# A change to a kernel

A Trainium2 kernel in raw Bass. Each change is traced through the code before it is run; then its result is given, and at the end why.

## The reference

~~~python
import numpy as np
import jax
import jax.numpy as jnp
def _softmax(x, axis=-1):
    return jax.nn.softmax(x, axis=axis)
def _gelu(x):
    return jax.nn.gelu(x, approximate=True)
def _silu(x):
    return jax.nn.silu(x)
def _sigmoid(x):
    return jax.nn.sigmoid(x)
def _layernorm(x, axis=-1, eps=1e-05):
    m = jnp.mean(x, axis=axis, keepdims=True)
    v = jnp.var(x, axis=axis, keepdims=True)
    return (x - m) / jnp.sqrt(v + eps)
def _scatter_add(tgt, idx, src, axis=0):
    return tgt.at[idx].add(src)
def _segment_sum(src, seg, n):
    return jax.ops.segment_sum(src, seg, n)
kernel_name = 'mk_sandwich_d1_jaxref_r4_2ba063'
def setup_inputs(seed: int=0):
    np.random.seed(seed)
    _w = jnp.asarray
    def _L0_attn_setup():
        import jax, jax.numpy as jnp
        import numpy as np
        N_HEAD = 16
        PAGE_SIZE = 64
        ROPE_THETA = 10000.0
        def _rope_tables(T, D, dtype):
            inv = 1.0 / ROPE_THETA ** (np.arange(0, D, 2, dtype=np.float32) / D)
            ang = np.outer(np.arange(T, dtype=np.float32), inv)
            return (jnp.asarray(np.cos(ang), dtype), jnp.asarray(np.sin(ang), dtype))
        def _apply_rope(x, cos, sin):
            x1 = x[..., 0::2]
            x2 = x[..., 1::2]
            c = cos[None, :, None, :]
            s = sin[None, :, None, :]
            out = jnp.stack([x1 * c - x2 * s, x1 * s + x2 * c], axis=-1)
            return out.reshape(x.shape)
        key = jax.random.key(seed)
        ks = jax.random.split(key, 6)
        B, T, E = (2, 512, 256)
        L = E // 2
        sc = lambda fan: 1.0 / np.sqrt(fan)
        return {'x': jax.random.normal(ks[0], (B, T, E), jnp.float32), 'wq': jax.random.normal(ks[1], (E, E), jnp.float32) * sc(E), 'w_down': jax.random.normal(ks[2], (E, L), jnp.float32) * sc(E), 'wk_up': jax.random.normal(ks[3], (L, E), jnp.float32) * sc(L), 'wv_up': jax.random.normal(ks[4], (L, E), jnp.float32) * sc(L), 'wo': jax.random.normal(ks[5], (E, E), jnp.float32) * sc(E)}
    _L0_attn_in = _L0_attn_setup()
    def _L0_ffn_setup():
        import jax, jax.numpy as jnp
        import numpy as np
        D_IN, D_HID = (256, 1024)
        def _ternary(key, shape):
            return jax.random.randint(key, shape, -1, 2).astype(jnp.float32)
        def _tlin(x, w, s):
            return jnp.einsum('bsi,oi->bso', x, w) * s
        key = jax.random.key(seed)
        ks = jax.random.split(key, 12)
        inv = lambda fan: 1.0 / np.sqrt(fan).astype(np.float32)
        return {'x': jax.random.normal(ks[0], (4, 512, D_IN), dtype=jnp.float32), 'w1_w': _ternary(ks[1], (D_HID, D_IN)), 'w1_s': jax.random.uniform(ks[2], (D_HID,), dtype=jnp.float32) * inv(D_IN), 'w2_w': _ternary(ks[3], (D_HID, D_IN)), 'w2_s': jax.random.uniform(ks[4], (D_HID,), dtype=jnp.float32) * inv(D_IN), 'h1_w': _ternary(ks[5], (D_HID, D_HID)), 'h1_s': jax.random.uniform(ks[6], (D_HID,), dtype=jnp.float32) * inv(D_HID), 'h2_w': _ternary(ks[7], (D_HID, D_HID)), 'h2_s': jax.random.uniform(ks[8], (D_HID,), dtype=jnp.float32) * inv(D_HID), 'w3_w': _ternary(ks[9], (D_IN, D_HID)), 'w3_s': jax.random.uniform(ks[10], (D_IN,), dtype=jnp.float32) * inv(D_HID)}
    _L0_ffn_in = _L0_ffn_setup()
    _d = {'L0_attn_x': _L0_attn_in['x'], 'L0_attn_wq': _L0_attn_in['wq'], 'L0_attn_w_down': _L0_attn_in['w_down'], 'L0_attn_wk_up': _L0_attn_in['wk_up'], 'L0_attn_wv_up': _L0_attn_in['wv_up'], 'L0_attn_wo': _L0_attn_in['wo'], 'L0_ffn_w1_w': _L0_ffn_in['w1_w'], 'L0_ffn_w1_s': _L0_ffn_in['w1_s'], 'L0_ffn_w2_w': _L0_ffn_in['w2_w'], 'L0_ffn_w2_s': _L0_ffn_in['w2_s'], 'L0_ffn_h1_w': _L0_ffn_in['h1_w'], 'L0_ffn_h1_s': _L0_ffn_in['h1_s'], 'L0_ffn_h2_w': _L0_ffn_in['h2_w'], 'L0_ffn_h2_s': _L0_ffn_in['h2_s'], 'L0_ffn_w3_w': _L0_ffn_in['w3_w'], 'L0_ffn_w3_s': _L0_ffn_in['w3_s']}
    _x0 = _d['L0_attn_x']
    _d['L0_attn_x'] = jax.random.normal(jax.random.fold_in(jax.random.key(seed), 1), (16, 512, 256), dtype=_x0.dtype)
    del _x0
    return _d
def reference(L0_attn_x, L0_attn_wq, L0_attn_w_down, L0_attn_wk_up, L0_attn_wv_up, L0_attn_wo, L0_ffn_w1_w, L0_ffn_w1_s, L0_ffn_w2_w, L0_ffn_w2_s, L0_ffn_h1_w, L0_ffn_h1_s, L0_ffn_h2_w, L0_ffn_h2_s, L0_ffn_w3_w, L0_ffn_w3_s):
    def _L0_attn_ref(x, wq, w_down, wk_up, wv_up, wo):
        import jax, jax.numpy as jnp
        import numpy as np
        N_HEAD = 16
        PAGE_SIZE = 64
        ROPE_THETA = 10000.0
        def _rope_tables(T, D, dtype):
            inv = 1.0 / ROPE_THETA ** (np.arange(0, D, 2, dtype=np.float32) / D)
            ang = np.outer(np.arange(T, dtype=np.float32), inv)
            return (jnp.asarray(np.cos(ang), dtype), jnp.asarray(np.sin(ang), dtype))
        def _apply_rope(x, cos, sin):
            x1 = x[..., 0::2]
            x2 = x[..., 1::2]
            c = cos[None, :, None, :]
            s = sin[None, :, None, :]
            out = jnp.stack([x1 * c - x2 * s, x1 * s + x2 * c], axis=-1)
            return out.reshape(x.shape)
        B, T, E = x.shape
        H = N_HEAD
        D = E // H
        q = (x @ wq).reshape(B, T, H, D)
        lat = x @ w_down
        k = (lat @ wk_up).reshape(B, T, H, D)
        v = (lat @ wv_up).reshape(B, T, H, D)
        cos, sin = _rope_tables(T, D, x.dtype)
        q = _apply_rope(q, cos, sin)
        k = _apply_rope(k, cos, sin)
        scale = 1.0 / jnp.sqrt(jnp.asarray(D, x.dtype))
        scores = jnp.einsum('bqhd,bkhd->bhqk', q, k) * scale
        pages = jnp.arange(T) // PAGE_SIZE
        allowed = pages[None, :] <= pages[:, None]
        scores = jnp.where(allowed[None, None], scores, jnp.finfo(scores.dtype).min)
        attn = jax.nn.softmax(scores, axis=-1)
        out = jnp.einsum('bhqk,bkhd->bqhd', attn, v).reshape(B, T, E)
        return out @ wo
    def _L0_ffn_ref(x, w1_w, w1_s, w2_w, w2_s, h1_w, h1_s, h2_w, h2_s, w3_w, w3_s):
        import jax, jax.numpy as jnp
        import numpy as np
        D_IN, D_HID = (256, 1024)
        def _ternary(key, shape):
            return jax.random.randint(key, shape, -1, 2).astype(jnp.float32)
        def _tlin(x, w, s):
            return jnp.einsum('bsi,oi->bso', x, w) * s
        h = jax.nn.silu(_tlin(x, w1_w, w1_s)) * _tlin(x, w2_w, w2_s)
        h = jax.nn.gelu(_tlin(h, h1_w, h1_s), approximate=False)
        h = jax.nn.gelu(_tlin(h, h2_w, h2_s), approximate=False)
        return _tlin(h, w3_w, w3_s)
    x = L0_attn_x
    x = x + _layernorm(_L0_attn_ref(_layernorm(x, axis=-1), L0_attn_wq, L0_attn_w_down, L0_attn_wk_up, L0_attn_wv_up, L0_attn_wo), axis=-1)
    x = x + _layernorm(_L0_ffn_ref(_layernorm(x, axis=-1), L0_ffn_w1_w, L0_ffn_w1_s, L0_ffn_w2_w, L0_ffn_w2_s, L0_ffn_h1_w, L0_ffn_h1_s, L0_ffn_h2_w, L0_ffn_h2_s, L0_ffn_w3_w, L0_ffn_w3_s), axis=-1)
    return x
_drawn_inputs = setup_inputs
def setup_inputs(seed=0):
    import zlib
    import numpy as np
    out = dict(_drawn_inputs(seed))
    spreads = {}
    factors = {}
    for name, (base, spread) in spreads.items():
        noise = np.random.default_rng([zlib.crc32(name.encode()), seed]).standard_normal(out[name].shape)
        drawn = base * np.exp(spread * noise) if base else spread * noise
        out[name] = jnp.asarray(drawn.astype(out[name].dtype))
    for name, factor in factors.items():
        out[name] = (out[name] * factor).astype(out[name].dtype)
    return out
~~~

## The kernel

This version passes the check below. Parts that the changes do not touch are left out, as marked.

~~~python
from contextlib import ExitStack
import numpy as np
import concourse.bass as bass
from concourse import mybir
F32 = mybir.dt.float32
BF16 = mybir.dt.bfloat16
ALU = mybir.AluOpType
ACT = mybir.ActivationFunctionType
AX = mybir.AxisListType
P = 128
B, T, E = 16, 512, 256
L = E // 2
H, D = 16, 16
F = 1024
PAGE = 64
TT = T // P
KE = E // P
KF = F // P
HG = 4
NG = H // HG
VW = D + 1
COL = 32
EPS = 1e-5
SCALE = float(D) ** -0.5
MASKED = -1e30
ROWS_QK = 7 * D
ROW_MASK = ROWS_QK
ROW_MAX = ROW_MASK + TT
Q_STACK = ((0, 0, 1), (0, 1, 1), (0, 2, 1), (1, 3, 1), (1, 4, 1), (1, 5, 1), (2, 6, 1))
K_STACK = ((0, 0, 3), (0, 3, 3), (0, 6, 1))
STACKS = 16 * (len(Q_STACK) + len(K_STACK))
WEIGHT_LOADS = 11
LN = TT + 7
STEPS = NG * TT
def program(nc, x, wq, wd, wk, wv, wo, w1, s1, w2, s2, h1, sh1, h2, sh2, w3, s3,
            cos, sin, qconst, kconst, ident, identb, out):
    scratch = nc.dram_tensor("qk_parts", [2, 3, 2, P, T], BF16).ap()
    max_scratch = nc.dram_tensor("max_parts", [3 * H, T], BF16).ap()
    with ExitStack() as ctx:
        def sb(name, shape, dt=F32):
            return ctx.enter_context(nc.sbuf_tensor(name, shape, dt))
        def sem(name):
            return ctx.enter_context(nc.semaphore(name))
        w1_sb, w2_sb = sb("w1_sb", [P, KE, F]), sb("w2_sb", [P, KE, F])
        h1_sb, h2_sb = sb("h1_sb", [P, KF, F]), sb("h2_sb", [P, KF, F])
        w3_sb = sb("w3_sb", [P, KF, E])
# ... lines 47 to 50 left out
        s_sb = sb("s_sb", [P, 4, KF])
        s3_sb = sb("s3_sb", [P, E])
# ... lines 53 to 61 left out
        on = sb("on", [P, TT, E])
        x1n, x1o = sb("x1n", [P, TT, E]), sb("x1o", [P, TT, E])
        turned = sb("turned", [P, KE, T])
        hid_a, hid_b = sb("hid_a", [P, KF, T]), sb("hid_b", [P, KF, T])
        probs = hid_b[:, :, :].rearrange("p (s h) t -> p s h t", s=2)
        tmp = sb("tmp", [P, 2, T])
        xt = hid_a[:, 0:TT * E // T, :].rearrange("p a (b e) -> p (a b) e", e=E)
        og = rot[:, 1, 1, :]
        mt = parts[0:3 * H, 0, 0, :]
        xnT = rot[:, 0, :, :]
        latT = rot[:, 1, 0, :]
        stage = tmp[:, :, :].rearrange("p a (b e) -> p (a b) e", e=E)
        st = [sb(f"st{n}", [P, TT, 6]) for n in range(4)]
        mv = [sb(f"mv{n}", [P, 3, TT]) for n in range(4)]
        rs = [sb(f"rs{n}", [P, TT]) for n in range(4)]
        ps = ctx.enter_context(nc.psum_tensor("ps", [P, 8, T], F32))
        ps_mt = ps[:, 4, :].bitcast(BF16)[:, 0:T]
        weights_in, wffn_in, const_in, pool_const = (sem(n) for n in
                                                     ("weights_in", "wffn_in", "const_in", "pool_const"))
        sums_clear, max_out = sem("sums_clear"), sem("max_out")
        scratch_in = [sem(f"scratch_in{n}") for n in range(2)]
        x_in, xr_in, stack_in, mrow_in, out_done = (
            sem(n) for n in ("x_in", "xr_in", "stack_in", "mrow_in", "out_done"))
# ... lines 85 to 96 left out
        onT_ps, onT_sb, wo_ps, x2T_ps, x2T_sb = (
            sem(n) for n in ("onT_ps", "onT_sb", "wo_ps", "x2T_ps", "x2T_sb"))
        l1_ps, silu_done, g1_done, l2_ps, g2_done, l3_ps, g3_done, w3_ps, w3_used = (
            sem(n) for n in ("l1_ps", "silu_done", "g1_done", "l2_ps", "g2_done", "l3_ps", "g3_done",
                             "w3_ps", "w3_used"))
        def schedule(eng, steps):
            steps(None, None, 0)
            steps(0, None, 1)
            steps(1, 0, 2)
            with eng.Fori(2, B - 1) as i:
                steps(i, i - 1, i + 1)
            steps(B - 1, B - 2, None)
            steps(None, B - 1, None)
        def later(b):
            return not (isinstance(b, int) and b == 0)
        block = ctx.enter_context(nc.Block())
        @block.sync
        def _(sp):
            def load_weights():
# ... lines 116 to 122 left out
                for dst, src in ((id_sb, ident), (idb_sb, identb)):
                    sp.dma_start(dst[:], src).then_inc(weights_in, 16)
                for n, s in enumerate((s1, s2, sh1, sh2)):
                    sp.dma_start(s_sb[:, n, :], s).then_inc(wffn_in, 16)
                sp.dma_start(s3_sb[:], s3.to_broadcast([P, E])).then_inc(wffn_in, 16)
                for dst, src in ((w1_sb, w1), (w2_sb, w2), (h1_sb, h1), (h2_sb, h2), (w3_sb, w3)):
                    sp.dma_start(dst[:], src.rearrange("(k p) n -> p k n", p=P)).then_inc(wffn_in, 16)
            def batch(dram, b):
                return dram[bass.ds(b, 1)].rearrange("a (t p) e -> p (a t) e", p=P)
            def load_x(b, f):
                if f is not None and later(f):
                    sp.wait_ge(w3_ps, TT * f)
                elif later(b):
                    sp.wait_ge(xT_ps, b)
                sp.dma_start(xt, batch(x, b)).then_inc(x_in, 16)
# ... lines 138 to 163 left out
            def store(b):
                sp.wait_ge(out_ready, b + 1)
                sp.dma_start(batch(out, b), stage).then_inc(out_done, 16)
            def steps(a, f, p):
                if p is not None:
                    load_x(p, f)
                    if not later(p):
                        load_weights()
                if a is not None:
                    reload_x(a)
                if p is not None:
                    stacks(p)
                    max_rows(p)
                if f is not None:
                    store(f)
            schedule(sp, steps)
            sp.wait_ge(out_done, 16 * B)
        @block.gpsimd
        def _(pool):
            def inverse_deviation(n, b):
                pool.wait_ge(stats[n], LN * (b + 1))
                nc.gpsimd.tensor_tensor(rs[n][:], mv[n][:, 2, :], half[:], ALU.pow).then_inc(rstd[n], 1)
            def split_rest(b, n):
                s = n % 2
                pool.wait_ge(high_done, 4 * b + n + 1)
                nc.gpsimd.tensor_tensor(rot[:, s, 1, :], rot[:, s, 0, :], parts[:, s, 0, :],
                                        ALU.subtract).then_inc(rest_done, 1)
                pool.wait_ge(rest_done, 4 * b + n + 1)
                pool.wait_ge(mid_done, 4 * b + n + 1)
                nc.gpsimd.tensor_tensor(parts[:, s, 2, :], rot[:, s, 1, :], parts[:, s, 1, :],
                                        ALU.subtract).then_inc(parts_ready, 1)
            def steps(a, f, p):
                if p is not None:
                    inverse_deviation(0, p)
                if p is not None:
                    for n in range(4):
                        split_rest(p, n)
                if a is not None:
                    inverse_deviation(1, a)
                    inverse_deviation(2, a)
                if f is not None:
                    inverse_deviation(3, f)
# ... lines 206 to 210 left out
        def _(act):
# ... lines 212 to 238 left out
            def exps(b):
                for u in range(2 * STEPS):
# ... lines 241 to 248 left out
                    nc.scalar.activation(probs[:, g % 2, two, 0:n], ps[:, two, 0:n], ACT.Exp,
                                         scale=SCALE).then_inc(exp_done, 1)
            def evac_onT(b):
                act.wait_ge(onT_ps, b + 1)
                nc.scalar.copy(turned[:], ps[:, 4:6, :]).then_inc(onT_sb, 1)
            def evac_x2T(b):
                act.wait_ge(x2T_ps, b + 1)
                nc.scalar.copy(turned[:], ps[:, 4:6, :]).then_inc(x2T_sb, 1)
            def evac_mT(b):
                act.wait_ge(mT_ps, b + 1)
                if later(b):
                    act.wait_ge(mrow_in, 16 * b)
                nc.scalar.copy(mt, ps_mt[0:3 * H]).then_inc(mT_sb, 1)
            def silu(b, m):
                act.wait_ge(l1_ps, 8 * b + m + 1)
                if m < 2 and later(b):
                    act.wait_ge(out_done, 16 * b)
                elif m >= 2:
                    act.wait_ge(g1_done, 8 * b + m - 1)
                nc.scalar.activation(tmp[:, m % 2, :], ps[:, 2 * (m % 2), :], ACT.Silu,
                                     scale=s_sb[:, 0, m:m + 1]).then_inc(silu_done, 1)
            def gelu(b, m, ready, dst, n, done):
                act.wait_ge(ready, 8 * b + m + 1)
                nc.scalar.activation(dst[:, m, :], ps[:, m % 4, :], ACT.Gelu,
                                     scale=s_sb[:, n, m:m + 1]).then_inc(done, 1)
            def steps(a, f, p):
                if f is not None:
                    keep_x1(f)
                if a is not None:
                    exps(a)
                if p is not None:
                    evac_xT(p)
                    evac_lat(p)
                    evac_v(p)
                for m in range(KF):
                    if f is not None:
                        silu(f, m)
                    if p is not None and m % 2 == 1:
                        split_high(p, m // 2)
                if a is not None:
                    evac_onT(a)
                if f is not None:
                    for m in range(KF):
                        gelu(f, m, l2_ps, hid_b, 2, g2_done)
                if a is not None:
                    evac_x2T(a)
                if f is not None:
                    for m in range(KF):
                        gelu(f, m, l3_ps, hid_a, 3, g3_done)
                if p is not None:
                    evac_mT(p)
            act.wait_ge(wffn_in, 160)
            schedule(act, steps)
        @block.vector
        def _(dve):
# ... lines 304 to 319 left out
            def normalise(n, b, dst, tiles, done):
                dve.wait_ge(rstd[n], b + 1)
                for t in range(TT):
                    nc.vector.tensor_scalar(dst(t), tiles(t), mv[n][:, 0, t:t + 1], rs[n][:, t:t + 1],
                                            ALU.subtract, ALU.mult).then_inc(done, 1)
# ... lines 325 to 327 left out
                normalise(0, b, lambda t: xt[:, t, :], lambda t: xt[:, t, :], xn_ready)
            def heads_out(b):
                for g in range(NG):
                    dve.wait_ge(av_done, STEPS * b + TT * (g + 1))
                    if g or later(b):
                        dve.wait_ge(o_ps, NG * b + g)
                    nc.vector.tensor_copy(og, ps[:, 4, :]).then_inc(o_sb, 1)
                    dve.wait_ge(o_ps, NG * b + g + 1)
                    if g or later(b):
                        dve.wait_ge(on_done, NG * b + g)
                    heads = ps[:, 5, :].rearrange("p (t h c) -> p t h c", t=TT, c=COL)
                    nc.vector.reciprocal(rsum[:], heads[:, :, :, D]).then_inc(r_done, 1)
                    dve.wait_ge(r_done, NG * b + g + 1)
                    if g == 0 and later(b):
                        dve.wait_ge(x2T_ps, b)
                    nc.vector.tensor_tensor(
                        on[:, :, g * HG * D:(g + 1) * HG * D].rearrange("p t (h d) -> p t h d", d=D),
                        heads[:, :, :, 0:D], rsum[:].unsqueeze(3).to_broadcast([P, TT, HG, D]),
                        ALU.mult).then_inc(on_done, 1)
            def rotate(b, n):
# ... lines 348 to 353 left out
                first, second = ((cos_sb, sin_sb), (sin_sb, cos_sb))[n % 2]
                nc.vector.tensor_tensor(rot[:, s, 0, :], ps[:, bank, :], first[:], ALU.mult).then_inc(terms, 1)
                nc.vector.tensor_tensor(rot[:, s, 1, :], ps[:, bank + 1, :], second[:], ALU.mult).then_inc(terms, 1)
                dve.wait_ge(terms, 8 * b + 2 * n + 2)
                nc.vector.tensor_tensor(rot[:, s, 0, :], rot[:, s, 0, :], rot[:, s, 1, :],
                                        (ALU.subtract, ALU.add)[n % 2]).then_inc(rotated, 1)
            def gate(b, m):
                dve.wait_ge(silu_done, 8 * b + m + 1)
                nc.vector.scalar_tensor_tensor(out=hid_a[:, m, :], in0=ps[:, 2 * (m % 2) + 1, :],
                                               scalar=s_sb[:, 1, m:m + 1], in1=tmp[:, m % 2, :],
                                               op0=ALU.mult, op1=ALU.mult).then_inc(g1_done, 1)
            def attn_norms(b):
                dve.wait_ge(wo_ps, b + 1)
                proj = lambda t: ps[:, 6 + t // 2, (t % 2) * E:(t % 2 + 1) * E]
                mean_variance(1, b, proj)
                normalise(1, b, lambda t: on[:, t, :], proj, x1_part)
                dve.wait_ge(x1_part, TT * (b + 1))
                dve.wait_ge(xr_in, 16 * (b + 1))
                nc.vector.tensor_tensor(x1n[:], x1n[:], on[:], ALU.add).then_inc(x1_ready, 1)
                dve.wait_ge(x1_ready, b + 1)
                mean_variance(2, b, lambda t: x1n[:, t, :])
                normalise(2, b, lambda t: on[:, t, :], lambda t: x1n[:, t, :], xn2_ready)
            def head_max(b, h2, t):
                u = TT * h2 + t
                n = P * (t + 1)
                dve.wait_ge(mx_ps, 32 * b + u + 1)
                two = slice(4 + 2 * (u % 2), 6 + 2 * (u % 2))
                nc.vector.tensor_reduce(mx[:, t, 2 * h2:2 * h2 + 2], ps[:, two, 0:n], AX.X,
                                        ALU.max).then_inc(mx_used, 1)
            def split_max(b):
# ... lines 384 to 388 left out
                dve.wait_ge(msplit, 4 * b + 2)
                nc.vector.tensor_copy(ms[:, :, 1, :], mr[:]).then_inc(msplit, 1)
                dve.wait_ge(msplit, 4 * b + 3)
                nc.vector.tensor_tensor(ms[:, :, 2, :], mr[:], ms[:, :, 1, :], ALU.subtract).then_inc(msplit, 1)
            def ffn_norm(b):
                for t in range(TT):
                    dve.wait_ge(w3_ps, TT * b + t + 1)
                    nc.vector.tensor_tensor(stage[:, t, :], ps[:, t, 0:E], s3_sb[:], ALU.mult).then_inc(w3_used, 1)
                dve.wait_ge(w3_used, TT * (b + 1))
                mean_variance(3, b, lambda t: stage[:, t, :])
                normalise(3, b, lambda t: stage[:, t, :], lambda t: stage[:, t, :], y_done)
                dve.wait_ge(y_done, TT * (b + 1))
                dve.wait_ge(x1_kept, b + 1)
                nc.vector.tensor_tensor(stage, stage, x1o[:], ALU.add).then_inc(out_ready, 1)
            def steps(a, f, p):
                if p is not None:
                    norm_x(p)
                if a is not None:
                    heads_out(a)
                for m in range(KF):
                    if f is not None:
                        gate(f, m)
                    if p is not None and m % 2 == 1:
                        rotate(p, m // 2)
                if a is not None:
                    attn_norms(a)
                if p is not None:
                    for h2 in range(H // 2):
                        for t in range(TT):
                            head_max(p, h2, t)
                    split_max(p)
                if f is not None:
                    ffn_norm(f)
            nc.vector.memset(ps[:, 4, :], 0.0).then_inc(sums_clear, 1)
            nc.vector.memset(ms[:], 0.0).then_inc(sums_clear, 1)
            dve.wait_ge(sums_clear, 2)
            dve.wait_ge(weights_in, WEIGHT_LOADS * 16)
            dve.wait_ge(wffn_in, 160)
            schedule(dve, steps)
        @block.tensor
        def _(pe):
            def transposes(src, bank):
                for k in range(KE):
                    for t in range(TT):
                        last = nc.tensor.transpose(ps[:, bank + k, t * P:(t + 1) * P],
                                                   src[:, t, k * P:(k + 1) * P], id_sb[:])
                return last
# ... lines 436 to 481 left out
            def turn_group(b, g):
                pe.wait_ge(o_sb, NG * b + g + 1)
                if g or later(b):
                    pe.wait_ge(on_done, NG * b + g)
                for t in range(TT):
                    last = nc.tensor.transpose(ps[:, 5, t * P:(t + 1) * P], og[:, t * P:(t + 1) * P], id_sb[:])
                last.then_inc(o_ps, 1)
# ... lines 489 to 499 left out
                    if gk % TT == 1 and gk > TT:
                        turn_group(b, gk // TT - 1)
                turn_group(b, NG - 1)
            def gated(b):
                pe.wait_ge(x2T_sb, b + 1)
                for m in range(KF):
                    if m >= 2:
                        pe.wait_ge(g1_done, 8 * b + m - 1)
                    for w, bank in ((w1_sb, 0), (w2_sb, 1)):
                        for k in range(KE):
                            last = nc.tensor.matmul(ps[:, 2 * (m % 2) + bank, :], w[:, k, m * P:(m + 1) * P],
                                                    turned[:, k, :], start=(k == 0), stop=(k == KE - 1))
                    last.then_inc(l1_ps, 1)
            def hidden(b, m, w, src, ready, own, done):
                pe.wait_ge(ready, 8 * (b + 1))
                if m >= 4:
                    pe.wait_ge(own, 8 * b + m - 3)
                for k in range(KF):
                    last = nc.tensor.matmul(ps[:, m % 4, :], w[:, k, m * P:(m + 1) * P], src[:, k, :],
                                            start=(k == 0), stop=(k == KF - 1))
                last.then_inc(done, 1)
            def output(b):
                pe.wait_ge(g3_done, 8 * (b + 1))
                for t in range(TT):
                    for k in range(KF):
                        last = nc.tensor.matmul(ps[:, t, 0:E], hid_a[:, k, t * P:(t + 1) * P], w3_sb[:, k, :],
                                                start=(k == 0), stop=(k == KF - 1))
                    last.then_inc(w3_ps, 1)
            def attn_out(b):
                pe.wait_ge(on_done, NG * (b + 1))
                transposes(on, 4).then_inc(onT_ps, 1)
                pe.wait_ge(onT_sb, b + 1)
                for t in range(TT):
                    for k in range(KE):
                        last = nc.tensor.matmul(ps[:, 6 + t // 2, (t % 2) * E:(t % 2 + 1) * E],
                                                turned[:, k, t * P:(t + 1) * P], wo_sb[:, k, :],
                                                start=(k == 0), stop=(k == KE - 1))
                last.then_inc(wo_ps, 1)
            def turn_x2(b):
                pe.wait_ge(xn2_ready, TT * (b + 1))
                transposes(on, 4).then_inc(x2T_ps, 1)
# ... lines 541 to 553 left out
            def turn_max(b):
                pe.wait_ge(msplit, 4 * (b + 1))
                for t in range(TT):
                    last = nc.tensor.transpose(ps_mt[:, t * P:(t + 1) * P], ms[:, t].rearrange("p r h -> p (r h)"),
                                               idb_sb[:])
                last.then_inc(mT_ps, 1)
            def steps(a, f, p):
                if a is not None:
                    attention(a, f)
                if p is not None:
                    project(p, a)
                if f is not None:
# ... lines 566 to 569 left out
                    if p is not None:
                        pe.wait_ge(v_sbs, p + 1)
                        pe.wait_ge(lat_sb, p + 1)
                    gated(f)
                if a is not None:
                    if p is not None:
                        pe.wait_ge(terms, 8 * (p + 1))
                    attn_out(a)
                if f is not None:
                    for m in range(KF):
                        hidden(f, m, h1_sb, hid_a, g1_done, g2_done, l2_ps)
                if a is not None:
                    turn_x2(a)
                    pe.wait_ge(x2T_sb, a + 1)
                for m in range(KF):
                    if f is not None:
                        hidden(f, m, h2_sb, hid_b, g2_done, g3_done, l3_ps)
                    if p is not None:
                        if m == 0 and a is None:
                            pe.wait_ge(terms, 8 * (p + 1))
                        max_scores(p, m)
                if p is not None:
                    turn_max(p)
                    pe.wait_ge(mT_sb, p + 1)
                if f is not None:
                    output(f)
            pe.wait_ge(sums_clear, 1)
            pe.wait_ge(weights_in, WEIGHT_LOADS * 16)
            pe.wait_ge(wffn_in, 160)
            schedule(pe, steps)
def tables():
    inv = 1.0 / 10000.0 ** (np.arange(0, D, 2, dtype=np.float32) / D)
    ang = np.outer(np.arange(T, dtype=np.float32), inv)
# ... lines 603 to 610 left out
def kernel(L0_attn_x, L0_attn_wq, L0_attn_w_down, L0_attn_wk_up, L0_attn_wv_up, L0_attn_wo,
# ... lines 612 to 616 left out
    cols = np.arange(E).reshape(H, D // 2, 2).transpose(2, 1, 0).reshape(E)
# ... lines 618 to 622 left out
        w1=np.asarray(L0_ffn_w1_w).T, s1=per_tile(L0_ffn_w1_s), w2=np.asarray(L0_ffn_w2_w).T,
        s2=per_tile(L0_ffn_w2_s), h1=np.asarray(L0_ffn_h1_w).T, sh1=per_tile(L0_ffn_h1_s),
        h2=np.asarray(L0_ffn_h2_w).T, sh2=per_tile(L0_ffn_h2_s), w3=np.asarray(L0_ffn_w3_w).T,
# ... lines 626 to 630 left out
    args = [nc.dram_tensor(n, a.shape, mybir.dt.from_np(a.dtype), kind="ExternalInput").ap()
            for n, a in arrays.items()]
    args.append(nc.dram_tensor("out", (B, T, E), F32, kind="ExternalOutput").ap())
# ... lines 634 to 636 left out
~~~

## The check

Each version is built for the chip and then run in the instruction-level simulator with its race detector on. The run must end, and the outputs must be finite and agree with the reference within bounds. A version can fail by a data race, a semaphore race, a deadlock, NaN or inf, wrong values, a read of memory that it has not written, or a refusal by the build. The simulator fills memory that was never written with NaN and refuses most reads of bytes that still belong to an earlier tile.

## Change 1, to the kernel above

~~~diff
--- before.py
+++ after.py
@@ -4,6 +4,8 @@
 from concourse import mybir
 F32 = mybir.dt.float32
 BF16 = mybir.dt.bfloat16
+F16 = mybir.dt.float16
+I32 = mybir.dt.int32
 ALU = mybir.AluOpType
 ACT = mybir.ActivationFunctionType
 AX = mybir.AxisListType
@@ -20,6 +22,10 @@
 NG = H // HG
 VW = D + 1
 COL = 32
+LOW = 2048.0
+S_IN, S_HID = 1.0 / 16, 1.0 / 32
+OUT_SCALE = 0.125
+SLOTS = 3
 EPS = 1e-5
 SCALE = float(D) ** -0.5
 MASKED = -1e30
@@ -62,6 +68,11 @@
         on = sb("on", [P, TT, E])
         x1n, x1o = sb("x1n", [P, TT, E]), sb("x1o", [P, TT, E])
         turned = sb("turned", [P, KE, T])
+        bad = sb("bad", [P, 32])
+        bad_row = sb("bad_row", [P, 1])
+        bad_all = sb("bad_all", [P, 1])
+        flag = sb("flag", [1, 1], I32)
+        s_sq = sb("s_sq", [P, 4, KF])
         hid_a, hid_b = sb("hid_a", [P, KF, T]), sb("hid_b", [P, KF, T])
         probs = hid_b[:, :, :].rearrange("p (s h) t -> p s h t", s=2)
         tmp = sb("tmp", [P, 2, T])
@@ -71,6 +82,14 @@
         xnT = rot[:, 0, :, :]
         latT = rot[:, 1, 0, :]
         stage = tmp[:, :, :].rearrange("p a (b e) -> p (a b) e", e=E)
+        arriving = hid_a[:, 2:2 + 2 * SLOTS, :].rearrange("p (s a) t -> p s (a t)", s=SLOTS)
+        chunks = [(w_sb, w, k, F, 1) for w_sb, w, n in ((w1_sb, w1, KE), (w2_sb, w2, KE), (h1_sb, h1, KF),
+                                                        (h2_sb, h2, KF)) for k in range(n)]
+        chunks += [(w3_sb, w3, k, E, F // E) for k in range(0, KF, F // E)]
+        def f16(tile):
+            n = tile.shape[1]
+            two = tile.bitcast(F16)
+            return two[:, 0:n], two[:, n:2 * n]
         st = [sb(f"st{n}", [P, TT, 6]) for n in range(4)]
         mv = [sb(f"mv{n}", [P, 3, TT]) for n in range(4)]
         rs = [sb(f"rs{n}", [P, TT]) for n in range(4)]
@@ -78,6 +97,11 @@
         ps_mt = ps[:, 4, :].bitcast(BF16)[:, 0:T]
         weights_in, wffn_in, const_in, pool_const = (sem(n) for n in
                                                      ("weights_in", "wffn_in", "const_in", "pool_const"))
+        chunk_in = [sem(f"chunk_in{n}") for n in range(SLOTS)]
+        converted, scales_seen, bad_summed, bad_total, flag_ready, float32_in = (
+            sem(n) for n in ("converted", "scales_seen", "bad_summed", "bad_total", "flag_ready", "float32_in"))
+        gated, split1, split2, split3, split_x, x2_done, gelu2_done, gelu3_done = (
+            sem(n) for n in ("gated", "split1", "split2", "split3", "split_x", "x2_done", "gelu2_done", "gelu3_done"))
         sums_clear, max_out = sem("sums_clear"), sem("max_out")
         scratch_in = [sem(f"scratch_in{n}") for n in range(2)]
         x_in, xr_in, stack_in, mrow_in, out_done = (
@@ -99,14 +123,26 @@
         l1_ps, silu_done, g1_done, l2_ps, g2_done, l3_ps, g3_done, w3_ps, w3_used = (
             sem(n) for n in ("l1_ps", "silu_done", "g1_done", "l2_ps", "g2_done", "l3_ps", "g3_done",
                              "w3_ps", "w3_used"))
-        def schedule(eng, steps):
-            steps(None, None, 0)
-            steps(0, None, 1)
-            steps(1, 0, 2)
-            with eng.Fori(2, B - 1) as i:
-                steps(i, i - 1, i + 1)
-            steps(B - 1, B - 2, None)
-            steps(None, B - 1, None)
+        def schedule(eng, steps, branch=False, before_general=None):
+            def rest(fast):
+                steps(1, 0, 2, fast)
+                with eng.Fori(2, B - 1) as i:
+                    steps(i, i - 1, i + 1, fast)
+                steps(B - 1, B - 2, None, fast)
+                steps(None, B - 1, None, fast)
+            steps(None, None, 0, None)
+            steps(0, None, 1, None)
+            if not branch:
+                rest(None)
+                return
+            eng.wait_ge(flag_ready, 1)
+            found = eng.value_load(flag[0:1, 0:1])
+            with eng.If(found < 1):
+                rest(True)
+            with eng.Else():
+                if before_general:
+                    before_general()
+                rest(False)
         def later(b):
             return not (isinstance(b, int) and b == 0)
         block = ctx.enter_context(nc.Block())
@@ -125,8 +161,16 @@
                 for n, s in enumerate((s1, s2, sh1, sh2)):
                     sp.dma_start(s_sb[:, n, :], s).then_inc(wffn_in, 16)
                 sp.dma_start(s3_sb[:], s3.to_broadcast([P, E])).then_inc(wffn_in, 16)
+            def load_chunks():
+                for c, (_, src, k, n, m) in enumerate(chunks):
+                    if c >= SLOTS:
+                        sp.wait_ge(converted, 3 * (c - SLOTS + 1))
+                    sp.dma_start(arriving[:, c % SLOTS, :].rearrange("p (k n) -> p k n", n=n),
+                                 src.rearrange("(k p) n -> p k n", p=P)[:, k:k + m, :]
+                                 ).then_inc(chunk_in[c % SLOTS], 16)
+            def load_float32():
                 for dst, src in ((w1_sb, w1), (w2_sb, w2), (h1_sb, h1), (h2_sb, h2), (w3_sb, w3)):
-                    sp.dma_start(dst[:], src.rearrange("(k p) n -> p k n", p=P)).then_inc(wffn_in, 16)
+                    sp.dma_start(dst[:], src.rearrange("(k p) n -> p k n", p=P)).then_inc(float32_in, 16)
             def batch(dram, b):
                 return dram[bass.ds(b, 1)].rearrange("a (t p) e -> p (a t) e", p=P)
             def load_x(b, f):
@@ -164,19 +208,21 @@
             def store(b):
                 sp.wait_ge(out_ready, b + 1)
                 sp.dma_start(batch(out, b), stage).then_inc(out_done, 16)
-            def steps(a, f, p):
+            def steps(a, f, p, fast):
                 if p is not None:
                     load_x(p, f)
                     if not later(p):
                         load_weights()
                 if a is not None:
                     reload_x(a)
+                    if not later(a):
+                        load_chunks()
                 if p is not None:
                     stacks(p)
                     max_rows(p)
                 if f is not None:
                     store(f)
-            schedule(sp, steps)
+            schedule(sp, steps, True, load_float32)
             sp.wait_ge(out_done, 16 * B)
         @block.gpsimd
         def _(pool):
@@ -192,9 +238,13 @@
                 pool.wait_ge(mid_done, 4 * b + n + 1)
                 nc.gpsimd.tensor_tensor(parts[:, s, 2, :], rot[:, s, 1, :], parts[:, s, 1, :],
                                         ALU.subtract).then_inc(parts_ready, 1)
-            def steps(a, f, p):
+            def steps(a, f, p, fast):
                 if p is not None:
                     inverse_deviation(0, p)
+                if a is not None and not later(a):
+                    pool.wait_ge(bad_summed, 1)
+                    nc.gpsimd.partition_all_reduce(bad_all[:], bad_row[:], P, bass.bass_isa.ReduceOp.add
+                                                   ).then_inc(bad_total, 1)
                 if p is not None:
                     for n in range(4):
                         split_rest(p, n)
@@ -251,9 +301,11 @@
             def evac_onT(b):
                 act.wait_ge(onT_ps, b + 1)
                 nc.scalar.copy(turned[:], ps[:, 4:6, :]).then_inc(onT_sb, 1)
-            def evac_x2T(b):
+            def evac_x2T(b, f):
                 act.wait_ge(x2T_ps, b + 1)
-                nc.scalar.copy(turned[:], ps[:, 4:6, :]).then_inc(x2T_sb, 1)
+                if f is not None:
+                    act.wait_ge(g2_done, 8 * (f + 1))
+                nc.scalar.copy(tmp[:], ps[:, 4:6, :]).then_inc(x2T_sb, 1)
             def evac_mT(b):
                 act.wait_ge(mT_ps, b + 1)
                 if later(b):
@@ -265,13 +317,19 @@
                     act.wait_ge(out_done, 16 * b)
                 elif m >= 2:
                     act.wait_ge(g1_done, 8 * b + m - 1)
+                else:
+                    act.wait_ge(x2_done, 1)
                 nc.scalar.activation(tmp[:, m % 2, :], ps[:, 2 * (m % 2), :], ACT.Silu,
                                      scale=s_sb[:, 0, m:m + 1]).then_inc(silu_done, 1)
-            def gelu(b, m, ready, dst, n, done):
+            def gelu(b, m, ready, n, done, used, before):
                 act.wait_ge(ready, 8 * b + m + 1)
-                nc.scalar.activation(dst[:, m, :], ps[:, m % 4, :], ACT.Gelu,
+                if m >= 2:
+                    act.wait_ge(used, 8 * b + m - 1)
+                else:
+                    act.wait_ge(*before)
+                nc.scalar.activation(tmp[:, m % 2, :], ps[:, m % 4, :], ACT.Gelu,
                                      scale=s_sb[:, n, m:m + 1]).then_inc(done, 1)
-            def steps(a, f, p):
+            def steps(a, f, p, fast):
                 if f is not None:
                     keep_x1(f)
                 if a is not None:
@@ -289,15 +347,16 @@
                     evac_onT(a)
                 if f is not None:
                     for m in range(KF):
-                        gelu(f, m, l2_ps, hid_b, 2, g2_done)
-                if a is not None:
-                    evac_x2T(a)
+                        gelu(f, m, l2_ps, 2, gelu2_done, g2_done, (g1_done, 8 * (f + 1)))
+                if a is not None:
+                    evac_x2T(a, f)
                 if f is not None:
                     for m in range(KF):
-                        gelu(f, m, l3_ps, hid_a, 3, g3_done)
+                        gelu(f, m, l3_ps, 3, gelu3_done, g3_done,
+                             (g2_done, 8 * (f + 1)) if a is None else (x2_done, a + 1))
                 if p is not None:
                     evac_mT(p)
-            act.wait_ge(wffn_in, 160)
+            act.wait_ge(wffn_in, 80)
             schedule(act, steps)
         @block.vector
         def _(dve):
@@ -328,6 +387,9 @@
                 normalise(0, b, lambda t: xt[:, t, :], lambda t: xt[:, t, :], xn_ready)
             def heads_out(b):
                 for g in range(NG):
+                    if not later(b):
+                        for c in range(g * len(chunks) // NG, (g + 1) * len(chunks) // NG):
+                            convert(c)
                     dve.wait_ge(av_done, STEPS * b + TT * (g + 1))
                     if g or later(b):
                         dve.wait_ge(o_ps, NG * b + g)
@@ -357,11 +419,63 @@
                 dve.wait_ge(terms, 8 * b + 2 * n + 2)
                 nc.vector.tensor_tensor(rot[:, s, 0, :], rot[:, s, 0, :], rot[:, s, 1, :],
                                         (ALU.subtract, ALU.add)[n % 2]).then_inc(rotated, 1)
-            def gate(b, m):
+            def split(src, high, low, scale, steps_done, at, done):
+                nc.vector.tensor_scalar(high, src, scale, None, ALU.mult).then_inc(steps_done, 1)
+                dve.wait_ge(steps_done, at + 1)
+                nc.vector.scalar_tensor_tensor(out=src, in0=src, scalar=scale, in1=high, op0=ALU.mult,
+                                               op1=ALU.subtract).then_inc(steps_done, 1)
+                dve.wait_ge(steps_done, at + 2)
+                nc.vector.tensor_scalar(low, src, LOW, None, ALU.mult).then_inc(done, 1)
+            def gate(b, m, fast):
                 dve.wait_ge(silu_done, 8 * b + m + 1)
-                nc.vector.scalar_tensor_tensor(out=hid_a[:, m, :], in0=ps[:, 2 * (m % 2) + 1, :],
+                dst = tmp[:, m % 2, :]
+                nc.vector.scalar_tensor_tensor(out=dst, in0=ps[:, 2 * (m % 2) + 1, :],
                                                scalar=s_sb[:, 1, m:m + 1], in1=tmp[:, m % 2, :],
-                                               op0=ALU.mult, op1=ALU.mult).then_inc(g1_done, 1)
+                                               op0=ALU.mult, op1=ALU.mult).then_inc(gated, 1)
+                dve.wait_ge(gated, 8 * b + m + 1)
+                if fast:
+                    split(dst, *f16(hid_a[:, m, :]), 1.0, split1, 16 * b + 2 * m, g1_done)
+                else:
+                    nc.vector.tensor_copy(hid_a[:, m, :], dst).then_inc(g1_done, 1)
+            def take(b, m, fast, ready, dst, scale, steps_done, done):
+                dve.wait_ge(ready, 8 * b + m + 1)
+                if fast:
+                    split(tmp[:, m % 2, :], *f16(dst[:, m, :]), scale, steps_done, 16 * b + 2 * m, done)
+                else:
+                    nc.vector.tensor_copy(dst[:, m, :], tmp[:, m % 2, :]).then_inc(done, 1)
+            def take_x2(b, fast):
+                dve.wait_ge(x2T_sb, b + 1)
+                if fast:
+                    both = turned[:].bitcast(F16)
+                    split(tmp[:], both[:, :, 0:T], both[:, :, T:2 * T], 1.0, split_x, 2 * b, x2_done)
+                else:
+                    nc.vector.tensor_copy(turned[:], tmp[:]).then_inc(x2_done, 1)
+            def convert(c):
+                w_sb, _, k, n, m = chunks[c]
+                dve.wait_ge(chunk_in[c % SLOTS], 16 * (c // SLOTS + 1))
+                w = arriving[:, c % SLOTS, :].rearrange("p (k n) -> p k n", n=n)
+                both = w_sb[:, k:k + m, :].bitcast(F16)
+                whole, low = both[:, :, 0:n], both[:, :, n:2 * n]
+                nc.vector.tensor_scalar(low, w, 1.0 / LOW, 1.0 / LOW, ALU.mult, ALU.min).then_inc(converted, 1)
+                dve.wait_ge(converted, 3 * c + 1)
+                nc.vector.tensor_scalar(whole, low, -1.0 / LOW, LOW, ALU.max, ALU.mult).then_inc(converted, 1)
+                dve.wait_ge(converted, 3 * c + 2)
+                nc.vector.scalar_tensor_tensor(out=w, in0=whole, scalar=1.0, in1=w, op0=ALU.mult,
+                                               op1=ALU.not_equal, accum_out=bad[:, c:c + 1]).then_inc(converted, 1)
+            def check_scales():
+                nc.vector.tensor_tensor(s_sq[:], s_sb[:], s_sb[:], ALU.mult).then_inc(scales_seen, 1)
+                dve.wait_ge(scales_seen, 1)
+                for n, most in ((0, S_IN), (2, S_HID)):
+                    nc.vector.tensor_scalar(s_sq[:, n:n + 2, :], s_sq[:, n:n + 2, :], most * most, None,
+                                            ALU.is_gt).then_inc(scales_seen, 1)
+                dve.wait_ge(scales_seen, 3)
+                nc.vector.tensor_reduce(bad[:, len(chunks):len(chunks) + 1],
+                                        s_sq[:].rearrange("p a k -> p (a k)"), AX.X, ALU.add).then_inc(scales_seen, 1)
+                dve.wait_ge(scales_seen, 4)
+                dve.wait_ge(converted, 3 * len(chunks))
+                nc.vector.tensor_reduce(bad_row[:], bad[:, 0:len(chunks) + 1], AX.X, ALU.add).then_inc(bad_summed, 1)
+                dve.wait_ge(bad_total, 1)
+                nc.vector.tensor_copy(flag[:], bad_all[0:1, :]).then_inc(flag_ready, 1)
             def attn_norms(b):
                 dve.wait_ge(wo_ps, b + 1)
                 proj = lambda t: ps[:, 6 + t // 2, (t % 2) * E:(t % 2 + 1) * E]
@@ -390,41 +504,55 @@
                 nc.vector.tensor_copy(ms[:, :, 1, :], mr[:]).then_inc(msplit, 1)
                 dve.wait_ge(msplit, 4 * b + 3)
                 nc.vector.tensor_tensor(ms[:, :, 2, :], mr[:], ms[:, :, 1, :], ALU.subtract).then_inc(msplit, 1)
-            def ffn_norm(b):
+            def ffn_norm(b, fast):
                 for t in range(TT):
                     dve.wait_ge(w3_ps, TT * b + t + 1)
-                    nc.vector.tensor_tensor(stage[:, t, :], ps[:, t, 0:E], s3_sb[:], ALU.mult).then_inc(w3_used, 1)
+                    nc.vector.scalar_tensor_tensor(out=stage[:, t, :], in0=ps[:, t, 0:E],
+                                                   scalar=1.0 / OUT_SCALE if fast else 1.0, in1=s3_sb[:],
+                                                   op0=ALU.mult, op1=ALU.mult).then_inc(w3_used, 1)
                 dve.wait_ge(w3_used, TT * (b + 1))
                 mean_variance(3, b, lambda t: stage[:, t, :])
                 normalise(3, b, lambda t: stage[:, t, :], lambda t: stage[:, t, :], y_done)
                 dve.wait_ge(y_done, TT * (b + 1))
                 dve.wait_ge(x1_kept, b + 1)
                 nc.vector.tensor_tensor(stage, stage, x1o[:], ALU.add).then_inc(out_ready, 1)
-            def steps(a, f, p):
+            def steps(a, f, p, fast):
+                if f is not None and not later(f):
+                    take_x2(f, fast)
                 if p is not None:
                     norm_x(p)
                 if a is not None:
                     heads_out(a)
+                    if not later(a):
+                        check_scales()
                 for m in range(KF):
                     if f is not None:
-                        gate(f, m)
+                        gate(f, m, fast)
                     if p is not None and m % 2 == 1:
                         rotate(p, m // 2)
                 if a is not None:
                     attn_norms(a)
-                if p is not None:
-                    for h2 in range(H // 2):
+                if f is not None:
+                    for m in range(KF):
+                        take(f, m, fast, gelu2_done, hid_b, 1.0, split2, g2_done)
+                if a is not None and later(a):
+                    take_x2(a, fast)
+                for m in range(KF):
+                    if p is not None:
                         for t in range(TT):
-                            head_max(p, h2, t)
+                            head_max(p, m, t)
+                    if f is not None:
+                        take(f, m, fast, gelu3_done, hid_a, OUT_SCALE if fast else 1.0, split3, g3_done)
+                if p is not None:
                     split_max(p)
                 if f is not None:
-                    ffn_norm(f)
+                    ffn_norm(f, fast)
             nc.vector.memset(ps[:, 4, :], 0.0).then_inc(sums_clear, 1)
             nc.vector.memset(ms[:], 0.0).then_inc(sums_clear, 1)
             dve.wait_ge(sums_clear, 2)
             dve.wait_ge(weights_in, WEIGHT_LOADS * 16)
-            dve.wait_ge(wffn_in, 160)
-            schedule(dve, steps)
+            dve.wait_ge(wffn_in, 80)
+            schedule(dve, steps, True)
         @block.tensor
         def _(pe):
             def transposes(src, bank):
@@ -500,31 +628,36 @@
                     if gk % TT == 1 and gk > TT:
                         turn_group(b, gk // TT - 1)
                 turn_group(b, NG - 1)
-            def gated(b):
-                pe.wait_ge(x2T_sb, b + 1)
+            def products(out_, w, cols, src, tokens, fast, weights_first=True):
+                pairs = []
+                for k in range(src.shape[1]):
+                    if fast:
+                        pairs += list(zip(f16(w[:, k, :]), f16(src[:, k, :])))
+                    else:
+                        pairs.append((w[:, k, :], src[:, k, :]))
+                for n, (w_k, src_k) in enumerate(pairs):
+                    lhs, rhs = (w_k[:, cols], src_k[:, tokens]) if weights_first else (src_k[:, tokens], w_k[:, cols])
+                    last = nc.tensor.matmul(out_, lhs, rhs, start=(n == 0), stop=(n == len(pairs) - 1))
+                return last
+            def gated_in(b, fast):
+                pe.wait_ge(x2_done, b + 1)
                 for m in range(KF):
                     if m >= 2:
-                        pe.wait_ge(g1_done, 8 * b + m - 1)
+                        pe.wait_ge(gated, 8 * b + m - 1)
                     for w, bank in ((w1_sb, 0), (w2_sb, 1)):
-                        for k in range(KE):
-                            last = nc.tensor.matmul(ps[:, 2 * (m % 2) + bank, :], w[:, k, m * P:(m + 1) * P],
-                                                    turned[:, k, :], start=(k == 0), stop=(k == KE - 1))
+                        last = products(ps[:, 2 * (m % 2) + bank, :], w, slice(m * P, (m + 1) * P),
+                                        turned, slice(0, T), fast)
                     last.then_inc(l1_ps, 1)
-            def hidden(b, m, w, src, ready, own, done):
+            def hidden(b, m, w, src, ready, own, done, fast):
                 pe.wait_ge(ready, 8 * (b + 1))
                 if m >= 4:
                     pe.wait_ge(own, 8 * b + m - 3)
-                for k in range(KF):
-                    last = nc.tensor.matmul(ps[:, m % 4, :], w[:, k, m * P:(m + 1) * P], src[:, k, :],
-                                            start=(k == 0), stop=(k == KF - 1))
-                last.then_inc(done, 1)
-            def output(b):
+                products(ps[:, m % 4, :], w, slice(m * P, (m + 1) * P), src, slice(0, T), fast).then_inc(done, 1)
+            def output(b, fast):
                 pe.wait_ge(g3_done, 8 * (b + 1))
                 for t in range(TT):
-                    for k in range(KF):
-                        last = nc.tensor.matmul(ps[:, t, 0:E], hid_a[:, k, t * P:(t + 1) * P], w3_sb[:, k, :],
-                                                start=(k == 0), stop=(k == KF - 1))
-                    last.then_inc(w3_ps, 1)
+                    products(ps[:, t, 0:E], w3_sb, slice(0, E), hid_a, slice(t * P, (t + 1) * P), fast,
+                             weights_first=False).then_inc(w3_ps, 1)
             def attn_out(b):
                 pe.wait_ge(on_done, NG * (b + 1))
                 transposes(on, 4).then_inc(onT_ps, 1)
@@ -557,7 +690,7 @@
                     last = nc.tensor.transpose(ps_mt[:, t * P:(t + 1) * P], ms[:, t].rearrange("p r h -> p (r h)"),
                                                idb_sb[:])
                 last.then_inc(mT_ps, 1)
-            def steps(a, f, p):
+            def steps(a, f, p, fast):
                 if a is not None:
                     attention(a, f)
                 if p is not None:
@@ -570,20 +703,20 @@
                     if p is not None:
                         pe.wait_ge(v_sbs, p + 1)
                         pe.wait_ge(lat_sb, p + 1)
-                    gated(f)
+                    gated_in(f, fast)
                 if a is not None:
                     if p is not None:
                         pe.wait_ge(terms, 8 * (p + 1))
                     attn_out(a)
                 if f is not None:
                     for m in range(KF):
-                        hidden(f, m, h1_sb, hid_a, g1_done, g2_done, l2_ps)
+                        hidden(f, m, h1_sb, hid_a, g1_done, gelu2_done, l2_ps, fast)
                 if a is not None:
                     turn_x2(a)
                     pe.wait_ge(x2T_sb, a + 1)
                 for m in range(KF):
                     if f is not None:
-                        hidden(f, m, h2_sb, hid_b, g2_done, g3_done, l3_ps)
+                        hidden(f, m, h2_sb, hid_b, g2_done, gelu3_done, l3_ps, fast)
                     if p is not None:
                         if m == 0 and a is None:
                             pe.wait_ge(terms, 8 * (p + 1))
@@ -592,11 +725,10 @@
                     turn_max(p)
                     pe.wait_ge(mT_sb, p + 1)
                 if f is not None:
-                    output(f)
+                    output(f, fast)
             pe.wait_ge(sums_clear, 1)
             pe.wait_ge(weights_in, WEIGHT_LOADS * 16)
-            pe.wait_ge(wffn_in, 160)
-            schedule(pe, steps)
+            schedule(pe, steps, True, lambda: pe.wait_ge(float32_in, 80))
 def tables():
     inv = 1.0 / 10000.0 ** (np.arange(0, D, 2, dtype=np.float32) / D)
     ang = np.outer(np.arange(T, dtype=np.float32), inv)
~~~

### Trace

1. The diff in order.
- Constants LOW, S_IN, S_HID, OUT_SCALE, SLOTS.
- Small buffers `bad`, `bad_row`, `bad_all`, `flag`, `s_sq`. `arriving` aliases `hid_a` rows 2..7, with a `chunks` list and an `f16` view helper.
- New semaphores.
- `schedule` branches on `flag` for sync, vector and tensor.
- Sync: `load_chunks`, `load_float32`. Pool: one `partition_all_reduce`.
- Scalar: `evac_x2T` and both gelus now write `tmp`.
- Vector: `split`, `gate`, `take`, `take_x2`, `convert`, `check_scales`, a reordered `steps`, scaled `ffn_norm`.
- Tensor: `products`, waits on `x2_done`, `gated`, `gelu2_done`, `gelu3_done`.

2. Chunk geometry. `chunks` has 2+2+8+8+2 = 22 entries. Each is 1024 floats, two rows of `hid_a`, so three slots fill rows 2..7. `xt` covers rows 0..1, so `load_x(1)` does not overlap. `bad` columns 0..21 come from the converts and column 22 from the scales; the reduction reads 0:23. All are written and fit in 32.

3. Can a chunk be overwritten early? Chunk 3 waits `converted >= 3`, and chunk 0's third operation, the last to touch its slot, makes that 3. Chunk 21 waits for 57, the end of chunk 18. Each slot has its own DMA semaphore, reaching 16*(c//3+1), with one load in flight per slot. The waits 3c+1 and 3c+2 order the three Vector operations, as the Trainium skill requires for same-engine reads after writes (the VectorE page: the DRAIN does not make such a read safe).

4. Values and layout. For w = -1, low = -1/2048, exact in fp16, and whole = max(-1/2048, -1/2048)*2048 = -1. For 0 both are 0; for 1 both are right. `convert` puts whole at 0:n and low at n:2n of each k row. `f16(w[:, k, :])` uses n = shape[1], 1024 or 256, giving the same halves; w3 with m=4, n=256 also matches. The compare gives 0 for all ternary weights.

5. Does the product recover float32 quality? `split` stores high = fp16(x) and low = (x-high)*2048. The pairs give w*high + (w/2048)*(2048*(x-high)) = w*x to about 22 bits. Overflow: |x2| is at most 16 and scales are at most 1/16 and 1/32, so the gated product is at most about 256. The hidden outputs are far below 65504 for these inputs, and the last is stored times 0.125 and undone by `1.0 / OUT_SCALE`. Both operands of each matmul are fp16, with fp32 PSUM output. No wrong value here.

6. Flag. `scales_seen` runs 1, 3, 4 with waits 1, 3, 4. The uniform scales lie under the limits, so the sum is 0 and `found < 1` picks fast. If the accumulator column held something else, the general branch reloads float32 weights and Tensor waits `float32_in >= 80`, which is five loads. Either branch is complete. Scalar and Pool do not branch, and their code does not use `fast`. Their semaphore counts are the same either way: `g1_done`, `g2_done`, `g3_done` and `x2_done` each rise once per call in both forms.

7. Does the handshake deadlock in `steps(0, None, 1)`? Vector does `norm_x(1)`, fed by Pool's first call and by `load_x(1)`, both issued first. Then come the converts, fed by sync, which waits only on `converted`. `check_scales` raises `bad_summed`. After its first call Pool has only that wait before the reduction, and `split_rest(1)` depends on `rotate(1)`, which Vector reaches later. Sync reaches `stacks(1)` after the chunks, and raising the flag needs nothing from `stacks(1)`. It closes. The inside of `reload_x` is left out.

8. Removed waits. `wffn_in` now has five DMAs, 80, matching Scalar and Vector. Tensor lost its wait, but its first FFN weight read is in `gated_in(0)`, after `flag_ready`, which follows `converted >= 66`.

9. `tmp` ownership, b=0. `evac_x2T(0, None)` fills it; `take_x2(0)` reads and rewrites it; `silu(0, 0)` and `silu(0, 1)` wait `x2_done >= 1`. `silu m>=2` waits `g1_done >= m-1`, raised after the last split read. `gelu2` m<2 waits `g1_done >= 8`, later m waits on `g2_done`. `evac_x2T(1, 0)` waits `g2_done >= 8`. `gelu3` m<2 waits `x2_done >= 2`, m>=2 waits `g3_done`. `ffn_norm` writes `stage` after `w3_ps`, which follows `g3_done >= 8`. `silu(1, 0)` waits `out_done >= 16`. For middle b=7 the same terms are 56-based; last f=15 with a None waits `g2_done >= 128`. Closed.

10. `split` counters: two steps per call, 16 per batch, base 16*b+2*m; `split_x` base 2*b. For b=1, m=0 the base is 16, matching eight earlier calls.

11. `turned`. `take_x2(1)` overwrites it after `x2T_sb`, which follows `x2T_ps`, issued after the wo matmuls that read it. The Trainium skill's TensorE page says matmuls complete in program order. `evac_onT(1)` writes only after transposes behind `gated_in(0)`. Ordered.

12. PSUM. Tensor reuses pair m%2 after `gated >= 8b+m-1`; `gate` waited `silu_done`, so both readers are finished. `hidden` m>=4 waits on the gelu that read bank m%4, and m<4 is covered by `ready`. Banks 4:6 are kept from `max_scores` by `x2T_sb`.

13. Could the new Vector order lock? Scalar's `gelu3` m=2 needs `take` 0, which sits behind `head_max(p, 0, .)`, needing `max_scores(p, 0)` after `hidden` 0. Tensor's `hidden` m=6 needs `gelu3` m=2, hence `take` 0. All point backwards. `gelu2` m=2 needs `take` 0 behind `attn_norms`, needing `wo_ps`, earlier than `hidden` on Tensor. `turn_x2` needs only `xn2_ready`. No cycle.

14. `hid_a` and `hid_b` moved to a Vector writer. `take` into `hid_b` waits `gelu2_done`, behind `l2_ps`, behind attention's reads of probs. `take` into `hid_a` waits behind `l3_ps`, after the first hidden layer read it. Rows 0..1 are written by `gate` only after `l1_ps`, behind `project(p)`. Closed.

15. Legality: each two-input Vector operation has at most one PSUM operand; Pool touches only SBUF; `s_sq` and the rest add under 0.4 KiB. The builder's acceptance of `partition_all_reduce`, `value_load` and nested `If` with `Fori` is not shown by the code, and the Trainium skill does not say.

16. Weighing: no failure follows from the printed lines. The riskiest new access is the shared `tmp`, closed by `act.wait_ge(*before)` and `act.wait_ge(g2_done, 8 * (f + 1))`. The remaining doubt is the builder interfaces. The forecast is a pass.

Verdict before the run: it passes the check (chance of passing: 77 in 100).

### Result

The version passed the check.

## Why change 1 passed

A near version produced NaN or inf:

~~~text
NonfiniteError: turned has 957 nan elements, 1.46026611328125%
~~~

From that version to this one:

~~~diff
--- before.py
+++ after.py
@@ -518,4 +518,6 @@
                 nc.vector.tensor_tensor(stage, stage, x1o[:], ALU.add).then_inc(out_ready, 1)
             def steps(a, f, p, fast):
+                if f is not None and not later(f):
+                    take_x2(f, fast)
                 if p is not None:
                     norm_x(p)
@@ -534,5 +536,5 @@
                     for m in range(KF):
                         take(f, m, fast, gelu2_done, hid_b, 1.0, split2, g2_done)
-                if a is not None:
+                if a is not None and later(a):
                     take_x2(a, fast)
                 for m in range(KF):
~~~

The fragile place is batch 0's x2, which crosses the branch. `steps(0, None, 1, None)` runs before the flag is read, so `fast` is `None` there, while `gated_in(0, fast)` runs in `steps(1, 0, 2, fast)`. The rule comes from the code: the writer of `turned` must use the layout that its reader uses.

In the near version `take_x2(a, fast)` ran for batch 0 with `None`. It took the else line, `nc.vector.tensor_copy(turned[:], tmp[:])`, and stored float32. The fast `products` then read `f16(src[:, k, :])`, that is float32 words as pairs of fp16 numbers. Low mantissa bits can form an fp16 NaN. The message fits: 957 at 1.46026611328125% is 957 of 65536 = 128 × 512, one fp16 half of `turned[:, k, :]`. About half of those elements are low words, and about 1/32 of random low words have an all-ones exponent, which gives roughly 1024.

In this version `if a is not None and later(a):` skips that early call, and `if f is not None and not later(f): take_x2(f, fast)` makes it after the branch. The delay is safe: `tmp` is held by `act.wait_ge(x2_done, 1)`, Tensor waits `x2_done` in `gated_in`, and in the earlier step it waits only for `x2T_sb`. The general branch is not run.

On a chip. No chip run of this version is shown, and a pass in the simulator leaves that open.

The trace in hindsight. The forecast was right. The nearest step is 9: its `tmp` chain and the wait `x2_done >= 1` show that the delayed conversion of batch 0 is ordered. Steps 4 to 6 check the fp16 layout, the values and both branches, but no step asks which value of `fast` reaches batch 0's `take_x2`, so the main risk stayed unexamined. Steps 7 and 14 lean on the left-out `stacks` and `project`, and step 14 also on `attention`. The pass settles the doubt of step 15: the builder takes `partition_all_reduce`, `value_load` and `If` around `Fori`.

To carry over. When a kernel picks a data layout by a branch taken at run time, check for every buffer that crosses the branch point that the call writing it uses the layout that the call reading it uses, the first batch in particular.
